# A change to a kernel

A Trainium2 kernel in raw Bass. Each change is traced through the code before it is run; then its result is given, and at the end why.

## The inputs

From the reference program:

~~~python
kernel_name = 'mk_adj_preln_d4_adj_r2_e67ba2'
~~~

The reference program's inputs, by name, type and shape:

~~~text
x: float32 [4096, 128]
adj: float32 [4096, 4096]
L0_gnn_W1: float32 [128, 256]
L0_gnn_b1: float32 [256]
L0_gnn_W2: float32 [256, 128]
L0_gnn_b2: float32 [128]
L1_gnn_beta: float32 [1]
L2_gnn_W: float32 [2, 128, 64]
L2_gnn_a_self: float32 [2, 64]
L2_gnn_a_neigh: float32 [2, 64]
L2_gnn_bias: float32 [128]
L3_gnn_W: float32 [4, 128, 128]
L3_gnn_a_src: float32 [4, 128]
L3_gnn_a_tgt: float32 [4, 128]
~~~

## The kernel

This version passes the check below. Parts that the changes do not touch are left out, as marked.

~~~python
from contextlib import ExitStack
import numpy as np
import concourse.bass as bass
import concourse.mybir as mybir
F32 = mybir.dt.float32
F16 = mybir.dt.float16
I32 = mybir.dt.int32
ALU = mybir.AluOpType
ACT = mybir.ActivationFunctionType
X_AXIS = mybir.AxisListType.X
P = 128
N = 4096
D = 128
HID = 256
NT = N // P
BANK = 512
TPB = BANK // P
NCH = N // BANK
NQ = 4
QT = NT // NQ
H2, DH2 = 2, 64
H3 = 4
# ... lines 23 to 35 left out
def ts(i, n):
    return slice(i * n, (i + 1) * n)
# ... lines 38 to 46 left out
def row_tiles(dram):
    return dram.rearrange("(t p) d -> p t d", p=P)
# ... lines 49 to 86 left out
def transpose_rows_pe(nc, pe, rows, banks, identity, done, taken, ready=None):
    for c in range(NCH):
        if c >= len(banks):
            pe.wait_ge(taken, c - len(banks) + 1)
        if ready is not None and c % (NCH // NQ) == 0:
            pe.wait_ge(ready, c // (NCH // NQ) + 1)
        for s in range(TPB):
            last = nc.tensor.transpose(banks[c % len(banks)][:, ts(s, P)], rows(c * TPB + s), identity)
        last.then_inc(done, 1)
# ... lines 96 to 105 left out
        def _(pool):
            pool.sem_clear(range(first, end))
X_IN = "".join(f"x_in{q} " for q in range(NQ))
def sems(nc, mem, phase, names):
    return {n: mem.enter_context(nc.semaphore(f"{phase}_{n}")) for n in names.split()}
def layer0_features(nc, g, x_dram):
    with ExitStack() as mem:
        x = mem.enter_context(nc.sbuf_tensor("l0_x", [P, NT, D], F32))
        sq = mem.enter_context(nc.sbuf_tensor("l0_sq", [P, NT, D], F32))
        mean, var, inv = (mem.enter_context(nc.sbuf_tensor(f"l0_{n}", [P, NT], F32)) for n in ("mean", "var", "inv"))
        s = sems(nc, mem, "l0", X_IN + "ident zeroed centered squared var std rows tangent norm2 norm chain")
        h = g.rows
        block = mem.enter_context(nc.Block())
        @block.sync
        def _(sp):
            load_rows(nc, sp, x, x_dram, s)
        @block.gpsimd
        def _(pool):
            nc.gpsimd.memset(g.ones[:, :], 1.0).then_inc(s["ident"], 1)
            nc.gpsimd.memset(g.identity[:, :], 0.0).then_inc(s["zeroed"], 1)
            pool.wait_ge(s["zeroed"], 1)
            nc.gpsimd.affine_select(out=g.identity[:, :], in_=g.identity[:, :], compare_op=ALU.not_equal,
                                    fill=1.0, base=0, pattern=[[-1, P]], channel_multiplier=1).then_inc(s["ident"], 1)
# ... lines 129 to 145 left out
        def _(act):
            layer_norm_act(nc, act, s, h, sq, var)
            squares_act(nc, act, s, "tangent", h, sq)
            act.wait_ge(s["norm2"], 1)
            nc.scalar.activation(var[:, :], var[:, :], ACT.Sqrt).then_inc(s["norm"], 1)
def layer0_aggregate(nc, g, adj, adj_t):
    GR = BANK // P
    NG = NT // GR
# ... lines 154 to 158 left out
    BANKS = 4
    with ExitStack() as mem:
        blk = [mem.enter_context(nc.sbuf_tensor(f"a_adj{c}", [P, GR, CHT * P], F32)) for c in range(NLOAD)]
        out = [mem.enter_context(nc.sbuf_tensor(f"a_out{c}", [P, STT, BANK], F32)) for c in range(SLOTS)]
        tp = [mem.enter_context(nc.psum_tensor(f"a_tp{b}", [P, BANK], F32)) for b in range(BANKS)]
        acc = mem.enter_context(nc.psum_tensor("a_acc", [P, BANK], F32))
# ... lines 165 to 167 left out
        block = mem.enter_context(nc.Block())
# ... lines 169 to 175 left out
        def _(sp):
            def load(grp, c):
                src = adj_v[grp] if isinstance(grp, int) else adj_v[bass.ds(grp, 1)].rearrange("o p s j -> (o p) s j")
                sp.dma_start(blk[c][:, :, :], src[:, :, ts(c, CHT * P)]).then_inc(loaded[c], 16)
            def stores(grp, c):
                for q in (2 * c, 2 * c + 1):
                    sp.wait_ge(s["multiplied"], grp * NT + (q + 1) * STT)
                    sp.dma_start(adj_t_v[q, :, :, columns(grp)], out[q % SLOTS][:, :, :]).then_inc(stored[q % SLOTS], 16)
            for c in range(NLOAD):
                load(0, c)
            with sp.Fori(0, NG - 1) as grp:
                for c in range(NLOAD):
                    stores(grp, c)
                    load(grp + 1, c)
            for c in range(NLOAD):
                stores(NG - 1, c)
            for c in range(SLOTS):
                sp.wait_ge(stored[c], 16 * NG * NST // SLOTS)
        @block.tensor
        def _(pe):
            def copied(grp, jt, ahead):
                return grp * (NT // 2) + (jt - ahead) // 2 + 1
            def group(grp, first):
                for jt in range(NT + 1):
                    if jt < NT:
# ... lines 201 to 204 left out
                        for r in range(GR):
                            last = nc.tensor.transpose(tp[jt % BANKS][:, ts(r, P)],
# ... lines 207 to 234 left out
        def _(act):
            copies(act, nc.scalar.copy, 0, s["copied_act"])
        @block.vector
        def _(dve):
            copies(dve, nc.vector.tensor_copy, 1, s["copied_dve"])
def layer0_combine(nc, g, w1, b1, w2, b2, x_dram, x1_dram):
    HM = HID // P
    with ExitStack() as mem:
        agg = mem.enter_context(nc.sbuf_tensor("c_agg", [P, NT, D], F32))
        sq = mem.enter_context(nc.sbuf_tensor("c_sq", [P, NT, D], F32))
        x = mem.enter_context(nc.sbuf_tensor("c_x", [P, NT, D], F32))
        w1_sb = mem.enter_context(nc.sbuf_tensor("c_w1", [P, HID], F32))
        w2_sb = mem.enter_context(nc.sbuf_tensor("c_w2", [P, HM, D], F32))
        b1_sb = mem.enter_context(nc.sbuf_tensor("c_b1", [P, HM], F32))
        b2_sb = mem.enter_context(nc.sbuf_tensor("c_b2", [P, 1, D], F32))
        hid = [[mem.enter_context(nc.sbuf_tensor(f"c_hid{b}{m}", [P, BANK], F32)) for m in range(HM)] for b in range(2)]
        mean, n, inv, e, cosh = (mem.enter_context(nc.sbuf_tensor(f"c_{k}", [P, NT], F32)) for k in ("mean", "n", "inv", "e", "cosh"))
        banks = [mem.enter_context(nc.psum_tensor(f"c_bank{b}", [P, BANK], F32)) for b in range(2 * HM)]
        mlp = [mem.enter_context(nc.psum_tensor(f"c_mlp{b}", [P, BANK], F32)) for b in range(2)]
# ... lines 254 to 257 left out
        block = mem.enter_context(nc.Block())
        @block.sync
        def _(sp):
            sp.dma_start(x[:, :, :], row_tiles(x_dram)).then_inc(s["x_in"], 16)
            sp.dma_start(w1_sb[:, :], w1).then_inc(s["weights"], 16)
            sp.dma_start(w2_sb[:, :, :], w2.rearrange("(m p) d -> p m d", p=P)).then_inc(s["weights"], 16)
            with nc.allow_non_contiguous_dma("two columns of biases"):
                sp.dma_start(b1_sb[:, :], b1.rearrange("(m p) -> p m", p=P)).then_inc(s["weights"], 16)
            sp.dma_start(b2_sb[:, 0, :], b2.partition_broadcast(P)).then_inc(s["weights"], 16)
            for q in range(NQ):
                sp.wait_ge(s["added"], (q + 1) * CPQ)
                sp.dma_start(row_tiles(x1_dram)[:, ts(q, QT), :], x[:, ts(q, QT), :]).then_inc(s["x_out"], 16)
            sp.wait_ge(s["x_out"], 16 * NQ)
        @block.tensor
        def _(pe):
# ... lines 273 to 283 left out
            def output(c):
# ... lines 285 to 287 left out
                for r in range(TPB):
                    for m in range(HM):
                        last = nc.tensor.matmul(mlp[c % 2][:, ts(r, D)], hid[c % 2][m][:, ts(r, P)], w2_sb[:, m, :],
# ... lines 291 to 329 left out
        def _(dve):
            link = Link(dve, s["chain"])
            for q in range(NQ):
                last = sum_squares_dve(nc, dve, s, q, 0, sq, n)
# ... lines 334 to 344 left out
            for q in range(NQ):
                last = sum_squares_dve(nc, dve, s, q, NQ, sq, n)
# ... lines 347 to 371 left out
            for c in range(NCH):
                dve.wait_ge(s["mlp"], c + 1)
                part = x[:, ts(c, TPB), :].rearrange("p t d -> p (t d)")
                nc.vector.tensor_tensor(part, mlp[c % 2][:, :], part, ALU.add).then_inc(s["added"], 1)
# ... lines 376 to 383 left out
def layer1_features(nc, g, beta, left_dram):
    with ExitStack() as mem:
        sq = mem.enter_context(nc.sbuf_tensor("f1_sq", [P, NT, D], F32))
        left = mem.enter_context(nc.sbuf_tensor("f1_left", [P, NT, 2, P], F16))
        n, log, inv = (mem.enter_context(nc.sbuf_tensor(f"f1_{k}", [P, NT], F32)) for k in ("n", "log", "inv"))
        half_beta, share, inv_step = (mem.enter_context(nc.sbuf_tensor(f"f1_{k}", [P, 1], F32))
                                      for k in ("half_beta", "share", "inv_step"))
        tp = [mem.enter_context(nc.psum_tensor(f"f1_tp{b}", [P, BANK], F32)) for b in range(4)]
        lp = [mem.enter_context(nc.psum_tensor(f"f1_lp{b}", [P, BANK], F32)) for b in range(4)]
# ... lines 393 to 395 left out
        block = mem.enter_context(nc.Block())
        @block.sync
        def _(sp):
            sp.dma_start(half_beta[:, :], beta.partition_broadcast(P)).then_inc(s["beta_in"], 16)
            for q in range(NQ):
                sp.wait_ge(s["low"], (q + 1) * (NCH // NQ))
                sp.dma_start(left_dram[:, ts(q, QT), :, :], left[:, ts(q, QT), :, :]).then_inc(s["left_out"], 16)
            sp.wait_ge(s["left_out"], 16 * NQ)
        @block.vector
        def _(dve):
            link = Link(dve, s["chain"])
            scale_dve(nc, dve, link, s, h, var)
            for q in range(NQ):
                last = sum_squares_dve(nc, dve, s, q, 0, sq, n)
# ... lines 410 to 435 left out
        def _(act):
            root_act(nc, act, s, var)
            squares_act(nc, act, s, "rows", h, sq)
            act.wait_ge(s["norm2"], 1)
            nc.scalar.activation(n[:, :], n[:, :], ACT.Sqrt).then_inc(s["norm"], 1)
            act.wait_ge(s["clamped"], 1)
            nc.scalar.activation(log[:, :], n[:, :], ACT.Ln).then_inc(s["log"], 1)
            for c in range(NCH):
                act.wait_ge(s["transposed"], c + 1)
                nc.scalar.copy(g.unit_hi[:, ts(c, BANK)], tp[c % 4][:, :]).then_inc(s["high"], 1)
                nc.scalar.activation(left[:, ts(c, TPB), 0, :], tp[c % 4][:, :].rearrange("p (t c) -> p t c", t=TPB),
                                     ACT.Identity, scale=share[:, :]).then_inc(s["high"], 1)
            transpose_rows_act(nc, act, lambda c: g.log_row[:, ts(c, BANK)], lp, s["spread"], s["spread_out"])
        @block.tensor
        def _(pe):
            transpose_rows_pe(nc, pe, lambda t: sq[:, t, :], tp, g.identity[:, :], s["transposed"], s["low"], s["unit"])
            pe.wait_ge(s["log"], 1)
            for c in range(NCH):
                if c >= len(lp):
                    pe.wait_ge(s["spread_out"], c - len(lp) + 1)
                for r in range(TPB):
                    t = c * TPB + r
                    last = nc.tensor.matmul(lp[c % len(lp)][:, ts(r, P)], log[:, t:t + 1].to_broadcast([P, P]),
                                            g.identity[:, :], start=True, stop=True)
                last.then_inc(s["spread"], 1)
def layer2_features(nc, g, x_dram, w, a_self, a_neigh):
    with ExitStack() as mem:
        x = mem.enter_context(nc.sbuf_tensor("f2_x", [P, NT, D], F32))
        sq = mem.enter_context(nc.sbuf_tensor("f2_sq", [P, NT, D], F32))
        h = mem.enter_context(nc.sbuf_tensor("f2_h", [P, NT, D], F32))
        h_t = mem.enter_context(nc.sbuf_tensor("f2_ht", [P, N], F32))
        mean, var = (mem.enter_context(nc.sbuf_tensor(f"f2_{k}", [P, NT], F32)) for k in ("mean", "var"))
        w_sb = mem.enter_context(nc.sbuf_tensor("f2_w", [P, D + H2], F32))
# ... lines 469 to 472 left out
        tp = [mem.enter_context(nc.psum_tensor(f"f2_tp{b}", [P, BANK], F32)) for b in range(4)]
# ... lines 474 to 476 left out
        block = mem.enter_context(nc.Block())
# ... lines 478 to 482 left out
        def _(sp):
            load_rows(nc, sp, x, x_dram, s)
            sp.dma_start(w_sb[:, 0:D].rearrange("p (h d) -> p h d", h=H2), w.rearrange("h f d -> f h d")).then_inc(s["w_in"], 16)
            sp.dma_start(a_sb[:, 0, :], a_self.rearrange("h d -> (h d)").partition_broadcast(P)).then_inc(s["w_in"], 16)
            sp.dma_start(a_sb[:, 1, :], a_neigh.rearrange("h d -> (h d)").partition_broadcast(P)).then_inc(s["w_in"], 16)
        @block.vector
        def _(dve):
            link = Link(dve, s["chain"])
            layer_norm_dve(nc, dve, link, s, x, h, sq, mean, var)
            dve.wait_ge(s["w_in"], 48)
            for k, dst in ((0, w_sb[:, D:D + H2]), (1, w_neigh[:, :])):
                link(nc.vector.tensor_tensor(wa[:, k, :], w_sb[:, 0:D], a_sb[:, k, :], ALU.mult))
                link(nc.vector.tensor_reduce(dst, wa[:, k, :].rearrange("p (h d) -> p h d", h=H2), X_AXIS, ALU.add))
            for k in range(H2):
                nc.vector.tensor_scalar(w_neigh_all[:, k, :], g.ones[:, :], w_neigh[:, k:k + 1], None,
                                        ALU.mult).then_inc(s["weights"], 1)
            dve.wait_ge(s["projected"], NCH)
            nc.vector.tensor_copy(g.self_col[:, :, :], ps_self[:, :, :])
            spread_out(dve, nc.vector.tensor_copy, 1, s["spread_dve"])
        @block.scalar
        def _(act):
            layer_norm_act(nc, act, s, h, sq, var)
            transpose_rows_act(nc, act, lambda c: h_t[:, ts(c, BANK)], tp, s["transposed"], s["copied"])
            transpose_rows_act(nc, act, lambda c: g.rows[:, ts(c, TPB), :].rearrange("p t d -> p (t d)"), tp,
                               s["projected"], s["projected_out"])
            spread_out(act, nc.scalar.copy, 0, s["spread_act"])
        @block.tensor
        def _(pe):
            transpose_rows_pe(nc, pe, lambda t: h[:, t, :], tp, g.identity[:, :], s["transposed"], s["copied"], s["rows"])
            pe.wait_ge(s["weights"], H2)
            for c in range(NCH):
# ... lines 514 to 516 left out
                for r in range(TPB):
                    t = c * TPB + r
                    nc.tensor.matmul(ps_self[:, t, :], h_t[:, ts(t, P)], w_sb[:, D:D + H2], start=True, stop=True)
                    last = nc.tensor.matmul(tp[c % 4][:, ts(r, P)], h_t[:, ts(t, P)], w_sb[:, 0:D], start=True, stop=True)
# ... lines 521 to 528 left out
def masked_attention(nc, g, layer, adj, x_dram, x_next_dram, bias=None, left_dram=None):
    heads = 1 if layer == 1 else H2
    UN = 4
    RT = UN // heads
# ... lines 533 to 535 left out
    TPN = 2 if layer == 1 else 4
    TB = NT // TPB
    EX = 1 if layer == 1 else 2
# ... lines 539 to 541 left out
    with ExitStack() as mem:
# ... lines 543 to 547 left out
        part = sb("part", [P, N])
# ... lines 549 to 553 left out
        inv = sb("inv", [P, 2, UN])
        spare = sb("spare", [P, 1])
        tp = [psum(f"tp{b}", [P, TPB, P]) for b in range(TPN)]
# ... lines 557 to 563 left out
        else:
            sums = sb("sums", [P, UN])
            val, low, bias_sb = sb("val", [P, RT, D]), sb("low", [P, RT, D]), sb("bias", [P, D])
# ... lines 567 to 569 left out
        block = mem.enter_context(nc.Block())
# ... lines 571 to 589 left out
        def _(sp):
            def load(k, slot):
                src = adj_v[k] if isinstance(k, int) else adj_v[bass.ds(k, 1)].rearrange("o p j -> (o p) j")
                sp.dma_start(adj_sb[slot][:, :], src).then_inc(adj_in[slot], 16)
            if layer == 2:
                sp.dma_start(bias_sb[:, :], bias.partition_broadcast(P)).then_inc(s["bias_in"], 16)
            def load_left(k, b):
                src = left_dram[:, k, :, :] if isinstance(k, int) else \
# ... lines 598 to 612 left out
        def _(pool):
            def load(r):
                pool.dma_start(xg[:, :, :], row_tile(x_dram, RT * r, RT)).then_inc(s["x_in"], 16)
            def store(r):
                pool.wait_ge(s["x_ready"], r + 1)
                pool.dma_start(row_tile(x_next_dram, RT * r, RT), xg[:, :, :]).then_inc(s["x_out"], 16)
                pool.wait_ge(s["x_out"], (r + 1) * 16)
            load(0)
            with pool.Fori(0, NR - 1) as r:
                store(r)
                load(r + 1)
            store(NR - 1)
        @block.tensor
        def _(pe):
            def products(k, r, u, c):
# ... lines 628 to 634 left out
                for part, (lhs, rhs) in enumerate(((hi, g.unit_hi), (hi, g.unit_lo), (lo, g.unit_hi))):
                    for q in range(2):
                        last = nc.tensor.matmul(ps_s[c % 2][:, ts(q, BANK)], lhs, rhs[:, ts(2 * c + q, BANK)],
                                                start=(part == 0), stop=(part == 2))
                last.then_inc(s["products"], 1)
            def transposes(k, u, b):
# ... lines 641 to 646 left out
                for r in range(TPB):
                    last = nc.tensor.transpose(tp[b % TPN][:, r, :], score[u % 2][:, ts(b * TPB + r, P)], g.identity[:, :])
                last.then_inc(s["transposed"], 1)
            def values(k, r, u, first, n):
# ... lines 651 to 660 left out
                for jt in range(half * NT // 2 + first, half * NT // 2 + first + n):
                    cols = slice(0, D) if layer == 1 else ts(pair, DH2)
# ... lines 663 to 666 left out
            def rows_back(r):
# ... lines 668 to 671 left out
                for t in range(RT):
                    last = nc.tensor.transpose(ps_rows[:, ts(t, P)], out_t[:, ts(t, P)], g.identity[:, :])
                last.then_inc(s["rows"], 1)
            def slot(k, r, u):
# ... lines 676 to 700 left out
        def _(act):
            def gate(k):
                if not live(k, NU):
                    return
                row = slice(k, k + 1) if isinstance(k, int) else bass.ds(k, 1)
# ... lines 706 to 709 left out
            def softmax(k, u, r):
# ... lines 711 to 715 left out
                for x in range(EX):
                    cols = score[u % 2][:, ts(x, N // EX)]
# ... lines 718 to 737 left out
            def elu_exp(r):
                if live(r, NR):
                    act.wait_ge(s["lowered"], r + 1)
                    nc.scalar.activation(low[:, :, :], low[:, :, :], ACT.Exp).then_inc(s["elu_exp"], 1)
            def slot(k, r, u):
# ... lines 743 to 754 left out
        def _(dve):
# ... lines 756 to 758 left out
            def invert(r):
                if live(r, NR):
                    dve.wait_ge(s["exped"], (r + 1) * UN * EX)
                    if EX == 2:
                        nc.vector.tensor_tensor(sums[:, :], total[:, 0, :], total[:, 1, :],
                                                ALU.add).then_inc(s["summed_up"], 1)
                        dve.wait_ge(s["summed_up"], r + 1)
                        nc.vector.reciprocal(inverse(r, slice(0, UN)), sums[:, :]).then_inc(s["inv"], 1)
                    else:
                        nc.vector.reciprocal(inverse(r, slice(0, UN)), total[:, 0, :]).then_inc(s["inv"], 1)
            def finish(r):
                if not live(r, NR):
                    return
                dve.wait_ge(s["x_in"], (r + 1) * 16)
                dve.wait_ge(s["inv"], r + 1)
                dve.wait_ge(s["rows"], r + 1)
                for t in range(RT):
                    for h in range(heads):
                        cols = slice(h * D // heads, (h + 1) * D // heads)
                        u = h * RT + t
                        rows = ps_rows[:, t * P + cols.start:t * P + cols.stop]
                        if layer == 1:
                            last = nc.vector.scalar_tensor_tensor(xg[:, t, cols], rows, inverse(r, slice(u, u + 1)), xg[:, t, cols],
                                                                  ALU.mult, ALU.add)
                        else:
                            last = nc.vector.scalar_tensor_tensor(val[:, t, cols], rows, inverse(r, slice(u, u + 1)), bias_sb[:, cols],
                                                                  ALU.mult, ALU.add)
                last.then_inc(s["rows_read"], 1)
                dve.wait_ge(s["rows_read"], r + 2)
                if layer == 1:
                    nc.vector.memset(spare[:, :], 0.0).then_inc(s["x_ready"], 1)
                else:
                    nc.vector.tensor_scalar(low[:, :, :], val[:, :, :], 0.0, None, ALU.min).then_inc(s["lowered"], 1)
            def finish_elu(r):
                if not live(r, NR):
                    return
                dve.wait_ge(s["elu_exp"], r + 1)
                nc.vector.scalar_tensor_tensor(val[:, :, :], val[:, :, :], 0.0, low[:, :, :],
                                               ALU.max, ALU.add).then_inc(s["valued"], 1)
                dve.wait_ge(s["valued"], r + 1)
                nc.vector.scalar_tensor_tensor(xg[:, :, :], val[:, :, :], -1.0, xg[:, :, :],
                                               ALU.add, ALU.add).then_inc(s["x_ready"], 1)
            def scores(k, r, u):
# ... lines 802 to 804 left out
                if layer == 1 or u < 2:
                    dve.wait_ge(adj_in[u % 2], (r * 2 + u // 2 + 1) * 16 if layer == 1 else (r + 1) * 16)
                    nc.vector.tensor_scalar(mask[:, :], mask[:, :], 1.0, g.mask_step[:, :] if layer == 1 else NEG,
                                            ALU.subtract, ALU.mult).then_inc(s["masks"], 1)
                if layer == 1:
                    dve.wait_ge(s["part_ready"], k + 1)
                    for c in range(NS):
                        dve.wait_ge(s["products"], k * NS + c + 1)
                        nc.vector.scalar_tensor_tensor(part[:, ts(c, SCH)], part[:, ts(c, SCH)], 1.0, ps_s[c % 2][:, :],
                                                       ALU.add, ALU.mult).then_inc(s["gated"], 1)
                    dve.wait_ge(s["gated"], (k + 1) * NS)
                    dve.wait_ge(s["masks"], k + 1)
                else:
                    h, col = u // 2, RT * r + u % 2
                    this = slice(col, col + 1) if isinstance(col, int) else bass.ds(col, 1)
                    if not (isinstance(k, int) and k == 0):
                        dve.wait_ge(s["masked"], k)
                    nc.vector.tensor_scalar(part[:, :], g.neigh_row[:, h, :],
                                            g.self_col[:, this, h], None, ALU.add).then_inc(s["gated"], 1)
                    dve.wait_ge(s["gated"], k + 1)
                    dve.wait_ge(s["masks"], RT * r + u % 2 + 1)
                if not (isinstance(k, int) and k < 2):
                    dve.wait_ge(s["transposed"], (k - 1) * TB)
                nc.vector.memset(spare[:, :], 0.0)
                nc.vector.tensor_tensor_reduce(out=score[u % 2][:, :], in0=part[:, :], in1=mask[:, :], scale=-1.0,
                                               scalar=HIGHEST, op0=ALU.add, op1=ALU.min,
                                               accum_out=neg_top[:, u:u + 1]).then_inc(s["masked"], 1)
                if layer == 1:
                    dve.wait_ge(s["masked"], k + 1)
                    nc.vector.tensor_scalar(top_step[:, u:u + 1], neg_top[:, u:u + 1], g.step[:, :], None,
                                            ALU.mult).then_inc(s["topped"], 1)
            def slot(k, r, u):
                if u == 1:
                    invert(r - 1)
# ... lines 839 to 846 left out
            rounds(dve, slot)
def layer3_features(nc, g, x_dram, w, a_src, a_tgt, proj_dram, src_dram):
    BUFS = 6
    with ExitStack() as mem:
        x = mem.enter_context(nc.sbuf_tensor("f3_x", [P, NT, D], F32))
        sq = mem.enter_context(nc.sbuf_tensor("f3_sq", [P, NT, D], F32))
        h = mem.enter_context(nc.sbuf_tensor("f3_h", [P, NT, D], F32))
        mean, var = (mem.enter_context(nc.sbuf_tensor(f"f3_{k}", [P, NT], F32)) for k in ("mean", "var"))
        w_sb = mem.enter_context(nc.sbuf_tensor("f3_w", [P, H3, D], F32))
        a_sb = mem.enter_context(nc.sbuf_tensor("f3_a", [P, 2, H3, D], F32))
        wa = mem.enter_context(nc.sbuf_tensor("f3_wa", [P, 2, H3, D], F32))
        w_a = mem.enter_context(nc.sbuf_tensor("f3_w_a", [P, 2, H3], F32))
        proj = [mem.enter_context(nc.sbuf_tensor(f"f3_proj{b}", [P, H3 * D], F32)) for b in range(BUFS)]
        src_cols = mem.enter_context(nc.sbuf_tensor("f3_src_cols", [P, H3, NT], F32))
        src = mem.enter_context(nc.sbuf_tensor("f3_src", [H3 * NT, P], F32))
        tp = [mem.enter_context(nc.psum_tensor(f"f3_tp{b}", [P, BANK], F32)) for b in range(4)]
        ps_score = mem.enter_context(nc.psum_tensor("f3_ps_score", [P, NT, 2, H3], F32))
        ps_src = mem.enter_context(nc.psum_tensor("f3_ps_src", [H3 * NT, P], F32))
        s = sems(nc, mem, "f3", X_IN + "w_in centered squared var std chain rows weights transposed copied scored "
                                "src_cols src_rows src_copied projected out_act out_dve src_stored")
        stored = [mem.enter_context(nc.semaphore(f"f3_stored{b}")) for b in range(BUFS)]
        def projections_out(eng, copy, odd, out):
            for t in range(odd, NT, 2):
# ... lines 870 to 872 left out
                copy(proj[t % BUFS][:, :], tp[t % 4][:, :]).then_inc(out, 1)
        block = mem.enter_context(nc.Block())
        @block.sync
        def _(sp):
            load_rows(nc, sp, x, x_dram, s)
            sp.dma_start(w_sb[:, :, :], w.rearrange("h f o -> f h o")).then_inc(s["w_in"], 16)
            for k, a in ((0, a_src), (1, a_tgt)):
                sp.dma_start(a_sb[:, k, :, :].rearrange("p h o -> p (h o)"),
                             a.rearrange("h o -> (h o)").partition_broadcast(P)).then_inc(s["w_in"], 16)
            for t in range(NT):
                sp.wait_ge((s["out_act"], s["out_dve"])[t % 2], t // 2 + 1)
                sp.dma_start(proj_dram[ts(t, P), :], proj[t % BUFS][:, :]).then_inc(stored[t % BUFS], 16)
            sp.wait_ge(s["src_copied"], 1)
            sp.dma_start(src_dram.rearrange("h (t p) -> (h t) p", p=P), src[:, :]).then_inc(s["src_stored"], 16)
            sp.wait_ge(s["src_stored"], 16)
            for b in range(BUFS):
                sp.wait_ge(stored[b], 16 * len(range(b, NT, BUFS)))
        @block.vector
        def _(dve):
# ... lines 892 to 894 left out
            for k in range(2):
                link(nc.vector.tensor_tensor(wa[:, k, :, :], w_sb[:, :, :], a_sb[:, k, :, :], ALU.mult))
                nc.vector.tensor_reduce(w_a[:, k, :], wa[:, k, :, :], X_AXIS, ALU.add).then_inc(s["weights"], 1)
# ... lines 898 to 901 left out
            nc.vector.tensor_scalar(g.tgt_sloped[:, :, :], targets, SLOPE, None, ALU.mult)
            dve.wait_ge(s["src_rows"], 1)
            nc.vector.tensor_copy(src[:, :], ps_src[:, :]).then_inc(s["src_copied"], 1)
            projections_out(dve, nc.vector.tensor_copy, 1, s["out_dve"])
        @block.scalar
        def _(act):
            layer_norm_act(nc, act, s, h, sq, var)
            transpose_rows_act(nc, act, lambda c: g.h_t[:, ts(c, BANK)], tp, s["transposed"], s["copied"])
            projections_out(act, nc.scalar.copy, 0, s["out_act"])
        @block.tensor
        def _(pe):
            transpose_rows_pe(nc, pe, lambda t: h[:, t, :], tp, g.identity[:, :], s["transposed"], s["copied"], s["rows"])
            pe.wait_ge(s["weights"], 2)
            pe.wait_ge(s["copied"], NCH)
            for t in range(NT):
                last = nc.tensor.matmul(ps_score[:, t, :, :].rearrange("p k h -> p (k h)"), g.h_t[:, ts(t, P)],
                                        w_a[:, :, :].rearrange("p k h -> p (k h)"), start=True, stop=True)
            last.then_inc(s["scored"], 1)
            pe.wait_ge(s["src_cols"], 1)
            nc.tensor.transpose(ps_src[:, :], src_cols[:, :, :].rearrange("p h t -> p (h t)"), g.identity[:, :]).then_inc(s["src_rows"], 1)
            for t in range(NT):
                if t >= 4:
# ... lines 924 to 947 stand in the diff
        proj_v = proj_dram.rearrange("(q t p) (h o) -> h q p t o", t=UN, p=P, h=H3)
        def heads_and_groups(eng, head):
            head(0, True)
            with eng.Fori(1, H3) as h:
                head(h, False)
        @block.sync
        def _(sp):
            def load(k, slot):
# ... lines 956 to 985 stand in the diff
                rows = proj_v[h, q] if isinstance(h, int) and isinstance(q, int) else \
                    proj_v[(slice(h, h + 1) if isinstance(h, int) else bass.ds(h, 1)),
                           (slice(q, q + 1) if isinstance(q, int) else bass.ds(q, 1))].rearrange("a b p t o -> (a b p) t o")
                pool.dma_start(v[:, slot, :, :], rows).then_inc(s["v_in"], 16)
# ... lines 990 to 995 stand in the diff
                pool.wait_ge(s["v_in"], g_at * 16)
                rows = proj_v[(slice(h, h + 1) if isinstance(h, int) else bass.ds(h, 1)),
                              bass.ds(q, 1)].rearrange("a b p t o -> (a b p) t o")
                pool.dma_start(v[:, bass.ds(q % 2, 1), :, :].rearrange("p a t o -> p (a t) o"), rows).then_inc(s["v_in"], 16)
            with pool.Fori(2, NG) as q:
                group(0, q)
            with pool.Fori(1, H3) as h:
                with pool.Fori(0, NG) as q:
                    group(h, q)
        @block.tensor
        def _(pe):
            def group(h, q, first_head, first_group):
                for u in range(UN):
                    k = h * NT + q * UN + u
                    begin = first_group and u == 0
                    pe.wait_ge(s["scaled"], k + 1)
                    for c in range(NCH):
                        if begin and not first_head:
                            pe.wait_ge(s["taken"], (h - 1) * NCH + c + 1)
                        if first_group:
                            mm = nc.tensor.matmul(ps[:, c, :], scaled[u][:, :], e[u][:, ts(c, BANK)],
                                                  start=begin, stop=False, skip_group_check=True)
                        else:
# ... lines 1019 to 1031 stand in the diff
                                     accum_out=total[:, u:u + 1]).then_inc(s["exped"], 1)
            def group(h, q, first_head, first_group):
                for u in range(UN):
# ... lines 1035 to 1085 stand in the diff
                    dve.wait_ge(adj_in[u % 2], (k // 2 + 1) * 16 if isinstance(k, int) else
                                (h * (NT // 2) + q * (UN // 2) + u // 2 + 1) * 16)
                    dve.wait_ge(s["sloped"], k + 1)
                    start = first_head and first_group
                    col = g.tgt[:, :, :].rearrange("p h t -> p (h t)")
                    col = col[:, k:k + 1] if start else col[:, bass.ds(k, 1)]
# ... lines 1092 to 1148 stand in the diff
    src = nc.dram_tensor("src", [H3, N], F32, kind="Internal").ap()
    left = nc.dram_tensor("left", [P, NT, 2, P], F16, kind="Internal").ap()
    x1, x2, x3 = (nc.dram_tensor(f"x{k}", [N, D], F32, kind="Internal").ap() for k in (1, 2, 3))
    first_sem = next_semaphore(nc)
    with ExitStack() as mem:
        g = Shared()
        g.identity = mem.enter_context(nc.sbuf_tensor("identity", [P, P], F32))
        g.ones = mem.enter_context(nc.sbuf_tensor("ones", [P, P], F32))
        with nc.sbuf_tensor("rows", [P, NT, D], F32) as rows, nc.sbuf_tensor("var", [P, NT], F32) as var:
            g.rows, g.var = rows, var
            layer0_features(nc, g, x)
            with nc.sbuf_tensor("agg_t", [P, N], F32) as agg_t:
                g.agg_t = agg_t
                layer0_aggregate(nc, g, adj, adj_t)
                layer0_combine(nc, g, w["L0_gnn_W1"], w["L0_gnn_b1"], w["L0_gnn_W2"], w["L0_gnn_b2"], x, x1)
            with ExitStack() as m1:
                g.unit_hi = m1.enter_context(nc.sbuf_tensor("unit_hi", [P, N], F16))
                g.unit_lo = m1.enter_context(nc.sbuf_tensor("unit_lo", [P, N], F16))
                g.log_row = m1.enter_context(nc.sbuf_tensor("log_row", [P, N], F32))
                g.half_log = m1.enter_context(nc.sbuf_tensor("half_log", [P, NT], F32))
                g.step = m1.enter_context(nc.sbuf_tensor("step", [P, 1], F32))
                g.neg_step = m1.enter_context(nc.sbuf_tensor("neg_step", [P, 1], F32))
                g.mask_step = m1.enter_context(nc.sbuf_tensor("mask_step", [P, 1], F32))
                layer1_features(nc, g, w["L1_gnn_beta"], left)
                masked_attention(nc, g, 1, adj, x1, x2, left_dram=left)
            clear_semaphores(nc, first_sem, next_semaphore(nc))
            with ExitStack() as m2:
                g.neigh_row = m2.enter_context(nc.sbuf_tensor("neigh_row", [P, H2, N], F32))
                g.self_col = m2.enter_context(nc.sbuf_tensor("self_col", [P, NT, H2], F32))
                layer2_features(nc, g, x2, w["L2_gnn_W"], w["L2_gnn_a_self"], w["L2_gnn_a_neigh"])
                masked_attention(nc, g, 2, adj, x2, x3, bias=w["L2_gnn_bias"])
# ... lines 1180 to 1189 stand in the diff
    import numpy as _np
    import concourse.bacc as _bacc
    from concourse import mybir as _mybir
    from concourse.bass_utils import run_bass_kernel_spmd as _run
    nc = _bacc.Bacc("TRN2", target_bir_lowering=False, num_devices=1)
    arrays, args = {}, {}
    for name in _INS:
        a = _np.ascontiguousarray(inputs[name])
        arrays[f"in_{name}_dram"] = a
        args[name] = nc.dram_tensor(f"in_{name}_dram", a.shape, _mybir.dt.from_np(a.dtype), kind="ExternalInput").ap()
    out = nc.dram_tensor("out_0_dram", (N, D), _mybir.dt.float32, kind="ExternalOutput").ap()
    build(nc, args["x"], args["adj"], args, out)
    r = _run(nc, [arrays], core_ids=[0])
    return r.results[0]["out_0_dram"]
~~~

## The check

Each version is built for the chip and then run in the instruction-level simulator with its race detector on. The run must end, and the outputs must be finite and agree with the reference within bounds. A version can fail by a data race, a semaphore race, a deadlock, NaN or inf, wrong values, a read of memory that it has not written, or a refusal by the build. The simulator fills memory that was never written with NaN and refuses most reads of bytes that still belong to an earlier tile.

## Change 1, to the kernel above

~~~diff
--- before.py
+++ after.py
@@ -924,24 +924,26 @@
                     pe.wait_ge((s["out_act"], s["out_dve"])[t % 2], (t - 4) // 2 + 1)
                 nc.tensor.matmul(tp[t % 4][:, :], g.h_t[:, ts(t, P)], w_sb[:, :, :].rearrange("p h o -> p (h o)"),
                                  start=True, stop=True).then_inc(s["projected"], 1)
-def layer3_attention(nc, g, adj_t, proj_dram, src_dram):
+def layer3_attention(nc, g, adj_t, proj_dram, src_dram, x_dram, out):
     UN = 4
     NG = NT // UN
+    PIECE = N // (NT // 2)
+    SRC_IN = 16 * NT // 2
     with ExitStack() as mem:
         src = mem.enter_context(nc.sbuf_tensor("e_src", [P, 2, N], F32))
         adj_sb = [mem.enter_context(nc.sbuf_tensor(f"e_adj{b}", [P, N], F32)) for b in range(2)]
         e = [mem.enter_context(nc.sbuf_tensor(f"e_e{b}", [P, N], F32)) for b in range(UN)]
         v = mem.enter_context(nc.sbuf_tensor("e_v", [P, 2, UN, D], F32))
         scaled = [mem.enter_context(nc.sbuf_tensor(f"e_scaled{b}", [P, D], F32)) for b in range(UN)]
-        val = mem.enter_context(nc.sbuf_tensor("e_val", [P, N], F32))
+        x = mem.enter_context(nc.sbuf_tensor("e_x", [P, NT, D], F32))
         low = mem.enter_context(nc.sbuf_tensor("e_low", [P, N], F32))
-        acc = g.acc
+        acc = mem.enter_context(nc.sbuf_tensor("e_acc", [P, N], F32))
         neg_top, total, inv = (mem.enter_context(nc.sbuf_tensor(f"e_{k}", [P, UN], F32))
                                     for k in ("neg_top", "total", "inv"))
         spare = mem.enter_context(nc.sbuf_tensor("e_spare", [P, 1], F32))
         ps = mem.enter_context(nc.psum_tensor("e_ps", [P, NCH, BANK], F32))
-        s = sems(nc, mem, "e", "src_in v_in sloped leaky masked exped inv scaled multiplied taken lowered elu_exp "
-                               "valued acc_ready")
+        s = sems(nc, mem, "e", "src0_in src_in v_in sloped leaky masked exped inv scaled multiplied taken lowered elu_exp "
+                               "acc_ready x_in turned x_ready x_out")
         adj_in = [mem.enter_context(nc.semaphore(f"e_adj_in{b}")) for b in range(2)]
         block = mem.enter_context(nc.Block())
         adj_v = adj_t.rearrange("(k p) i -> k p i", p=P)
@@ -956,30 +958,37 @@
                 src_ap = adj_v[k] if isinstance(k, int) else adj_v[bass.ds(k, 1)].rearrange("o p i -> (o p) i")
                 sp.dma_start(adj_sb[slot][:, :], src_ap).then_inc(adj_in[slot], 16)
             def load_src(h, slot):
-                row = src_dram[h:h + 1, :] if isinstance(h, int) else src_dram[bass.ds(h, 1), :]
-                sp.dma_start(src[:, slot, :], row.rearrange("o n -> (o n)").partition_broadcast(P)).then_inc(s["src_in"], 16)
+                sp.dma_start(src[:, slot, :], src_dram[h, :].partition_broadcast(P)).then_inc(s["src0_in"], 16)
+            def src_piece(h, m):
+                row = src_dram[h] if isinstance(h, int) else src_dram[bass.ds(h, 1), :].rearrange("o n -> (o n)")
+                slot = h % 2
+                to = src[:, slot, :] if isinstance(h, int) else src[:, bass.ds(slot, 1), :].rearrange("p o n -> p (o n)")
+                cols = slice(m * PIECE, (m + 1) * PIECE) if isinstance(m, int) else bass.ds(m * PIECE, PIECE)
+                sp.dma_start(to[:, cols], row[cols].partition_broadcast(P)).then_inc(s["src_in"], 16)
             load_src(0, 0)
             load(0, 0)
             load(1, 1)
-            sp.wait_ge(s["src_in"], 16)
-            load_src(1, 1)
-            for k in range(2, NT):
-                sp.wait_ge(s["masked"], k - 1)
-                load(k, k % 2)
+            src_piece(1, 0)
+            with sp.Fori(1, NT // 2) as m:
+                for b in range(2):
+                    sp.wait_ge(s["masked"], m * 2 + b - 1)
+                    load(m * 2 + b, b)
+                src_piece(1, m)
             def head(h, last):
-                if not last:
-                    sp.wait_ge(s["leaky"], h * NT)
-                    sp.wait_ge(s["src_in"], (h + 1) * 16)
-                    slots = src[:, bass.ds((h + 1) % 2, 1), :].rearrange("p o n -> p (o n)")
-                    sp.dma_start(slots, src_dram[bass.ds(h + 1, 1), :].rearrange("o n -> (o n)").partition_broadcast(P)
-                                 ).then_inc(s["src_in"], 16)
                 with sp.Fori(0, NT // 2) as m:
                     for b in range(2):
                         sp.wait_ge(s["masked"], h * NT + m * 2 + b - 1)
                         load(m * 2 + b, b)
+                    if not last:
+                        sp.wait_ge(s["leaky"], h * NT + 1)
+                        src_piece(h + 1, m)
             with sp.Fori(1, H3 - 1) as h:
                 head(h, False)
             head(H3 - 1, True)
+            for c in range(NCH):
+                sp.wait_ge(s["x_ready"], c + 1)
+                sp.dma_start(row_tiles(out)[:, ts(c, TPB), :], x[:, ts(c, TPB), :]).then_inc(s["x_out"], 16)
+            sp.wait_ge(s["x_out"], 16 * NCH)
         @block.gpsimd
         def _(pool):
             def load(h, q, slot):
@@ -990,6 +999,7 @@
             load(0, 0, 0)
             pool.wait_ge(s["v_in"], 16)
             load(0, 1, 1)
+            pool.dma_start(x[:, :, :], row_tiles(x_dram)).then_inc(s["x_in"], 16)
             def group(h, q):
                 g_at = h * NG + q
                 pool.wait_ge(s["scaled"], g_at * UN - UN)
@@ -1019,13 +1029,29 @@
                             mm = nc.tensor.matmul(ps[:, c, :], scaled[u][:, :], e[u][:, ts(c, BANK)],
                                                   start=False, stop=(u == UN - 1), skip_group_check=True)
                     mm.then_inc(s["multiplied"], 1)
+                    if first_group and u in (1, 2):
+                        for c in range((u - 1) * NCH // 2, u * NCH // 2):
+                            nc.tensor.matmul(ps[:, c, :], g.identity[:, :], g.h_t[:, ts(c, BANK)],
+                                             start=False, stop=False, skip_group_check=True)
             def head(h, first):
                 group(h, 0, first, True)
                 with pe.Fori(1, NG) as q:
                     group(h, q, first, False)
             heads_and_groups(pe, head)
+            for c in range(NCH):
+                pe.wait_ge(s["taken"], (H3 - 1) * NCH + c + 1)
+                pe.wait_ge(s["acc_ready"], H3 + c + 1)
+                for r in range(TPB):
+                    last = nc.tensor.transpose(ps[:, c, ts(r, P)], acc[:, ts(c * TPB + r, P)], g.identity[:, :])
+                last.then_inc(s["turned"], 1)
         @block.scalar
         def _(act):
+            def scale(h, q, k, u):
+                act.wait_ge(s["v_in"], (h * NG + q + 1) * 16)
+                act.wait_ge(s["inv"], k + 1)
+                rows = v[:, q % 2, u, :] if isinstance(q, int) else \
+                    v[:, bass.ds(q % 2, 1), u, :].rearrange("p o d -> p (o d)")
+                nc.scalar.activation(scaled[u][:, :], rows, ACT.Identity, scale=inv[:, u:u + 1]).then_inc(s["scaled"], 1)
             def softmax(k, u):
                 act.wait_ge(s["masked"], k + 1)
                 nc.scalar.activation(e[u][:, :], e[u][:, :], ACT.Exp, scale=-1.0, bias=neg_top[:, u:u + 1],
@@ -1035,51 +1061,61 @@
                     k = h * NT + q * UN + u
                     start = first_head and first_group
                     if first_group and u == 0:
-                        act.wait_ge(s["src_in"], (h + 1) * 16)
+                        if first_head:
+                            act.wait_ge(s["src0_in"], 16)
+                        else:
+                            act.wait_ge(s["src_in"], h * SRC_IN)
                     if not start:
                         act.wait_ge(s["multiplied"], k - UN + 1)
                     col = g.tgt_sloped[:, :, :].rearrange("p h t -> p (h t)")
                     col = col[:, k:k + 1] if start else col[:, bass.ds(k, 1)]
                     row = src[:, 0, :] if first_head else src[:, bass.ds(h % 2, 1), :].rearrange("p o n -> p (o n)")
                     nc.scalar.activation(e[u][:, :], row, ACT.Identity, scale=SLOPE, bias=col).then_inc(s["sloped"], 1)
+                    if u >= 2:
+                        scale(h, q, k - 2, u - 2)
+                    elif not start:
+                        if first_group:
+                            scale(h - 1, NG - 1, k - 2, u + 2)
+                        else:
+                            scale(h, q - 1, k - 2, u + 2)
                     if not (start and u == 0):
                         softmax(k - 1, (u - 1) % UN)
+                    if first_group and u == 1 and not first_head:
+                        act.wait_ge(s["acc_ready"], h)
+                        act.wait_ge(s["multiplied"], h * NT)
+                        for c in range(NCH):
+                            lower(c)
                     if first_group and u == UN - 1 and not first_head:
-                        elu_exp(h - 1)
-            def elu_exp(h):
-                act.wait_ge(s["lowered"], h + 1)
-                nc.scalar.activation(low[:, :], low[:, :], ACT.Exp).then_inc(s["elu_exp"], 1)
+                        act.wait_ge(s["lowered"], h * NCH)
+                        nc.scalar.activation(low[:, :], low[:, :], ACT.Exp, scale=-1.0).then_inc(s["elu_exp"], 1)
+            def lower(c):
+                nc.scalar.activation(low[:, ts(c, BANK)], ps[:, c, :], ACT.Relu, scale=-1.0).then_inc(s["lowered"], 1)
             def head(h, first):
                 group(h, 0, first, True)
                 with act.Fori(1, NG) as q:
                     group(h, q, first, False)
             heads_and_groups(act, head)
+            scale(H3 - 1, NG - 1, H3 * NT - 2, UN - 2)
             softmax(H3 * NT - 1, UN - 1)
-            elu_exp(H3 - 1)
+            scale(H3 - 1, NG - 1, H3 * NT - 1, UN - 1)
+            act.wait_ge(s["acc_ready"], H3)
+            act.wait_ge(s["multiplied"], H3 * NT)
+            for c in range(NCH + 1):
+                if c < NCH:
+                    lower(c)
+                if c:
+                    act.wait_ge(s["lowered"], (H3 - 1) * NCH + c)
+                    part = low[:, ts(c - 1, BANK)]
+                    nc.scalar.activation(part, part, ACT.Exp, scale=-1.0).then_inc(s["elu_exp"], 1)
         @block.vector
         def _(dve):
-            def scale(h, q, k, u):
+            def invert(k, u):
                 dve.wait_ge(s["exped"], k + 1)
                 nc.vector.reciprocal(inv[:, u:u + 1], total[:, u:u + 1]).then_inc(s["inv"], 1)
-                dve.wait_ge(s["v_in"], (h * NG + q + 1) * 16)
-                dve.wait_ge(s["inv"], k + 1)
-                rows = v[:, q % 2, u, :] if isinstance(q, int) else \
-                    v[:, bass.ds(q % 2, 1), u, :].rearrange("p o d -> p (o d)")
-                nc.vector.tensor_scalar(scaled[u][:, :], rows, inv[:, u:u + 1], None, ALU.mult).then_inc(s["scaled"], 1)
-            def take(h):
-                dve.wait_ge(s["multiplied"], (h + 1) * NT)
-                for c in range(NCH):
-                    nc.vector.tensor_tensor(val[:, ts(c, BANK)], ps[:, c, :], g.h_t[:, ts(c, BANK)],
-                                            ALU.add).then_inc(s["taken"], 1)
-            def lower(h):
-                dve.wait_ge(s["taken"], (h + 1) * NCH)
-                nc.vector.tensor_scalar(low[:, :], val[:, :], 0.0, None, ALU.min).then_inc(s["lowered"], 1)
-            def add_elu(h):
-                dve.wait_ge(s["elu_exp"], h + 1)
-                nc.vector.scalar_tensor_tensor(val[:, :], val[:, :], 0.0, low[:, :], ALU.max, ALU.add).then_inc(s["valued"], 1)
-                dve.wait_ge(s["valued"], h + 1)
-                dve.wait_ge(s["acc_ready"], h + 1)
-                nc.vector.scalar_tensor_tensor(acc[:, :], val[:, :], -1.0, acc[:, :], ALU.add, ALU.add).then_inc(s["acc_ready"], 1)
+            def take(h, c):
+                dve.wait_ge(s["lowered"], h * NCH + c + 1)
+                part = acc[:, ts(c, BANK)]
+                nc.vector.scalar_tensor_tensor(part, ps[:, c, :], 0.0, part, ALU.max, ALU.add).then_inc(s["taken"], 1)
             def group(h, q, first_head, first_group):
                 for u in range(UN):
                     k = h * NT + q * UN + u
@@ -1092,57 +1128,44 @@
                     row = src[:, 0, :] if first_head else src[:, bass.ds(h % 2, 1), :].rearrange("p o n -> p (o n)")
                     nc.vector.scalar_tensor_tensor(e[u][:, :], row, col, e[u][:, :], ALU.add, ALU.max).then_inc(s["leaky"], 1)
                     dve.wait_ge(s["leaky"], k + 1)
-                    boundary = first_group and not first_head
-                    if boundary and u == 1:
-                        take(h - 1)
-                    if boundary and u == 2:
-                        lower(h - 1)
                     if first_head and first_group and u == 0:
                         nc.vector.memset(spare[:, :], 0.0)
-                    elif u > 0:
-                        scale(h, q, k - 1, u - 1)
-                    elif first_group:
-                        scale(h - 1, NG - 1, k - 1, UN - 1)
                     else:
-                        scale(h, q - 1, k - 1, UN - 1)
+                        invert(k - 1, (u - 1) % UN)
                     nc.vector.tensor_tensor_reduce(out=e[u][:, :], in0=e[u][:, :], in1=adj_sb[u % 2][:, :], scale=-1.0,
                                                    scalar=HIGHEST, op0=ALU.add, op1=ALU.min,
                                                    accum_out=neg_top[:, u:u + 1]).then_inc(s["masked"], 1)
+                    if first_group and not first_head and u == 1:
+                        dve.wait_ge(s["acc_ready"], h)
+                        for c in range(NCH):
+                            take(h - 1, c)
                 if first_group and not first_head:
-                    add_elu(h - 1)
+                    dve.wait_ge(s["elu_exp"], h)
+                    dve.wait_ge(s["taken"], h * NCH)
+                    nc.vector.scalar_tensor_tensor(acc[:, :], low[:, :], -1.0, acc[:, :], ALU.add, ALU.add).then_inc(s["acc_ready"], 1)
             def head(h, first):
                 group(h, 0, first, True)
                 with dve.Fori(1, NG) as q:
                     group(h, q, first, False)
             nc.vector.memset(acc[:, :], 0.0).then_inc(s["acc_ready"], 1)
             heads_and_groups(dve, head)
-            scale(H3 - 1, NG - 1, H3 * NT - 1, UN - 1)
-            take(H3 - 1)
-            lower(H3 - 1)
-            add_elu(H3 - 1)
-def layer3_output(nc, g, x_dram, out):
-    with ExitStack() as mem:
-        x = mem.enter_context(nc.sbuf_tensor("o_x", [P, NT, D], F32))
-        tp = [mem.enter_context(nc.psum_tensor(f"o_tp{b}", [P, BANK], F32)) for b in range(4)]
-        s = sems(nc, mem, "o", "x_in transposed added x_out")
-        block = mem.enter_context(nc.Block())
-        @block.sync
-        def _(sp):
-            sp.dma_start(x[:, :, :], row_tiles(x_dram)).then_inc(s["x_in"], 16)
-            for c in range(NCH):
-                sp.wait_ge(s["added"], c + 1)
-                sp.dma_start(row_tiles(out)[:, ts(c, TPB), :], x[:, ts(c, TPB), :]).then_inc(s["x_out"], 16)
-            sp.wait_ge(s["x_out"], 16 * NCH)
-        @block.tensor
-        def _(pe):
-            transpose_rows_pe(nc, pe, lambda t: g.acc[:, ts(t, P)], tp, g.identity[:, :], s["transposed"], s["added"])
-        @block.vector
-        def _(dve):
+            invert(H3 * NT - 1, UN - 1)
+            dve.wait_ge(s["acc_ready"], H3)
             dve.wait_ge(s["x_in"], 16)
-            for c in range(NCH):
-                dve.wait_ge(s["transposed"], c + 1)
-                part = x[:, ts(c, TPB), :].rearrange("p t d -> p (t d)")
-                nc.vector.scalar_tensor_tensor(part, tp[c % 4][:, :], 1.0 / H3, part, ALU.mult, ALU.add).then_inc(s["added"], 1)
+            for c in range(NCH + 3):
+                if c < NCH:
+                    take(H3 - 1, c)
+                if 1 <= c <= NCH:
+                    dve.wait_ge(s["elu_exp"], H3 - 1 + c)
+                    dve.wait_ge(s["taken"], (H3 - 1) * NCH + c)
+                    part = acc[:, ts(c - 1, BANK)]
+                    nc.vector.scalar_tensor_tensor(part, low[:, ts(c - 1, BANK)], -1.0, part,
+                                                   ALU.add, ALU.add).then_inc(s["acc_ready"], 1)
+                if c >= 3:
+                    m = c - 3
+                    dve.wait_ge(s["turned"], m + 1)
+                    part = x[:, ts(m, TPB), :].rearrange("p t d -> p (t d)")
+                    nc.vector.scalar_tensor_tensor(part, ps[:, m, :], 1.0 / H3, part, ALU.mult, ALU.add).then_inc(s["x_ready"], 1)
 def build(nc, x, adj, w, out):
     adj_t = nc.dram_tensor("adj_t", [N, N], F32, kind="Internal").ap()
     proj = nc.dram_tensor("proj", [N, H3 * D], F32, kind="Internal").ap()
@@ -1180,10 +1203,8 @@
         g.h_t = mem.enter_context(nc.sbuf_tensor("h_t", [P, N], F32))
         g.tgt = mem.enter_context(nc.sbuf_tensor("tgt", [P, H3, NT], F32))
         g.tgt_sloped = mem.enter_context(nc.sbuf_tensor("tgt_sloped", [P, H3, NT], F32))
-        g.acc = mem.enter_context(nc.sbuf_tensor("acc", [P, N], F32))
         layer3_features(nc, g, x3, w["L3_gnn_W"], w["L3_gnn_a_src"], w["L3_gnn_a_tgt"], proj, src)
-        layer3_attention(nc, g, adj_t, proj, src)
-        layer3_output(nc, g, x3, out)
+        layer3_attention(nc, g, adj_t, proj, src, x3, out)
 _INS = ['x', 'adj', 'L0_gnn_W1', 'L0_gnn_b1', 'L0_gnn_W2', 'L0_gnn_b2', 'L1_gnn_beta', 'L2_gnn_W', 'L2_gnn_a_self',
         'L2_gnn_a_neigh', 'L2_gnn_bias', 'L3_gnn_W', 'L3_gnn_a_src', 'L3_gnn_a_tgt']
 def kernel(**inputs):
~~~

### Trace

1. Hunks in order, all in layer 3.
 - Allocations: `e_val` becomes `e_x`, `acc` becomes local `e_acc`. New semaphores are `src0_in`, `x_in`, `turned`, `x_ready`, `x_out`; `valued` goes.
 - SP: the row of the next head is loaded into `src` in 16 pieces of PIECE = 4096/16 = 256 columns, counted on `src_in`. Output stores are appended.
 - Pool: one DMA fills `x`.
 - PE: identity matmuls add `g.h_t` into `ps`. Final transposes write `ps`.
 - ACT: `scale` moves here, and `lower` reads `ps` with Relu.
 - DVE: `invert`, `take(h, c)`, and a chunked tail.
 - `layer3_output` and `g.acc` are removed.

2. Space. `e_x` has the 16 KiB of `e_val`, and `e_acc` the 16 KiB of `g.acc`. The attention total does not grow. `ps` is [P, 8, 512] fp32, all 8 banks, as before. Semaphores: the `e` list goes from 14 to 18 names, and the 4 of the `o` list are gone, so the sum is equal. The clearing helper is partly left out; its unseen lines are not judged.

3. Can another piece satisfy a `src_in` wait? SRC_IN = 16*32/2 = 256, which is 16 pieces of 16. Head 1: piece 0, then m = 1..15, gives 256. Pieces of head 2 follow `wait_ge(s["leaky"], h * NT + 1)` = 33. Leaky k=32 needs sloped 33, and that activation follows `wait_ge(s["src_in"], h * SRC_IN)` = 256. So no later piece is in flight at the wait. Head 3 needs 768 = 3*256 and no further piece exists. The first row in slot 0 has its own count, `src0_in` 16.

4. Do pieces overwrite live data? Head 2 pieces go to slot 0, read in head 0. Leaky 33 covers every DVE read up to k=31, and each of those followed its ACT read through `sloped`. Head 3 into slot 1 has 65 and the same argument.

5. Does SP hang on that leaky wait? In head h, m=0, it comes after loads 0 and 1 of the head, which need masked h*32-1 and h*32. Leaky k=h*32 needs adjacency tile 0, just loaded, and the row, fully issued in the prior head. No cycle. The prologue waits masked m*2+b-1: 1 and 2 for tiles 2 and 3, up to 30 for tile 31, the old numbers.

6. ACT steady state at k=10: wait multiplied 7, sloped 10, scale(8) with inv 9, softmax(9) with masked 10. DVE at k=10: leaky, invert(9) with exped 10, masked 10. invert(8) was done in DVE step 9, after softmax(8) in ACT step 9. PE 8 starts after scale(8); ACT step 11 asks multiplied 8, meaning PE 7. Everything points backwards.

7. Reuse in step 6. scale(8) writes `scaled[0]`, last read by PE 4; multiplied 7 covers PE 6. invert(9) overwrites `inv` column 1, read by scale(5). Does that rest on queue order alone? No: sloped 10 waited multiplied 7, so PE 6 had waited scaled 7, and DVE waits sloped 11. softmax(9) overwrites `total` column 1 read by reciprocal 5; ACT had waited inv 9. The ttr at 10 overwrites `neg_top` column 2 after exped 10, past softmax(6).

8. First trips: k=0 and k=1 in `start` issue no scale, k=2 issues scale(0), k=3 scale(1). Next group u=0: scale(h, q-1, k-2, 2), u=1 slot 3. Across heads, `scale(h - 1, NG - 1, ...)` picks `v` slot 7%2 = 1 and waits v_in h*8*16, right. Pool reuses a `v` slot after scaled g_at*4-4, which now comes from the true reader, ACT. One `v` load is in flight at a time.

9. Head boundary, h=1. ACT u=1: sloped 33, scale(31), softmax(32), then acc_ready 1 (the memset), multiplied 32, eight `lower`. PE 31 needs scaled 32, just issued. DVE u=1 issues masked 33 before taking, and its invert(32) needs softmax(32), which precedes the lowers. PE 32 needs scaled 33, issued at ACT u=2, and taken c+1. No ring closes.

10. Bank conflicts? take(h-1,c) waits lowered (h-1)*8+c+1, so DVE reads bank c after ACT left it, while ACT is at c+1 or later. PE opens bank c only after taken. The Trainium skill's PSUM page makes same-bank, same-quadrant accesses by two engines an error even for two reads; here each bank passes ACT, DVE, PE in turn.

11. Identity matmuls: after u=1 banks 0..3, after u=2 banks 4..7, `start=False`, in each head's first group. Every bank was started at u=0, so bits are set and `identity.T @ h_t` adds once per bank. MATMULs complete in program order (TensorE page), so multiplied h*32 covers them. Both operands are fp32 in SBUF.

12. Values. low = relu(-v), then exp(-low) = exp(min(v,0)); acc gains max(v,0), then low-1. This is ELU as before. The in-place Exp waits lowered h*8. DVE waits elu_exp h and taken h*8, then raises acc_ready to h+1. The next `lower` into `low` waits acc_ready h, so the previous read of `low` is over. take's read of `acc` waits it too.

13. ACT tail: scale(126), softmax(127), scale(127) with inv 128 from DVE's final invert. acc_ready 4 = memset plus heads 1..3. lowered runs 25..32; Exp of chunk c-1 waits 24+c; elu_exp goes 4..11. DVE waits 3+c for chunk c-1: c=1 gives 4, c=8 gives 11. taken 24+c covers take(c-1).

14. PE tail: chunk c waits taken 24+c+1 and acc_ready 5+c. Chunk 0 gets acc_ready 5 at DVE iteration 1, and DVE waits turned 1 at iteration 3. The last is acc_ready 12 at c=8, turned 8 at c=10. The transposes overwrite a bank whose last group ended with `stop=(u == UN - 1)`. Does any engine still read bank c? Both reads are behind taken.

15. Output: `x` is filled by Pool and read after x_in 16. Transposed tile c*4+r lands on `x` tile c*4+r, scaled by 1/4. SP waits x_ready c+1, then x_out 128. Each STT has at most one PSUM input. Relu from PSUM to SBUF is legal on ScalarE.

16. Builder forms: `row[cols]` and `to[:, cols]` apply a second runtime slice after one on h. Passing code slices at run time after a rearrange, and twice in one index; two chained slices and the added ACT registers cannot be settled from the page. The element offsets, h*4096 + m*256, are right.

17. Weighing: no fault was found. The riskiest new access is the triple use of each `ps` bank at head boundaries and in the tail, closed by `dve.wait_ge(s["lowered"], h * NCH + c + 1)` and PE's wait on `taken`. The remaining doubt is the builder's handling of chained runtime slices. A pass is expected.

Verdict before the run: it passes the check (chance of passing: 86 in 100).

### Result

The version passed the check.

## Why change 1 passed

A near version failed with a semaphore race:

~~~text
SemaphoreRace: Activation (I-7462) waits for semaphore $111 e_src_in >= 16, which can be met by SP (I-6951) (incremented it to 16) and also by SP (I-6954) (incremented it to 32): on hardware the wait may pass after either.
~~~

From that version to this one:

~~~diff
--- before.py
+++ after.py
@@ -943,5 +943,5 @@
         spare = mem.enter_context(nc.sbuf_tensor("e_spare", [P, 1], F32))
         ps = mem.enter_context(nc.psum_tensor("e_ps", [P, NCH, BANK], F32))
-        s = sems(nc, mem, "e", "src_in v_in sloped leaky masked exped inv scaled multiplied taken lowered elu_exp "
+        s = sems(nc, mem, "e", "src0_in src_in v_in sloped leaky masked exped inv scaled multiplied taken lowered elu_exp "
                                "acc_ready x_in turned x_ready x_out")
         adj_in = [mem.enter_context(nc.semaphore(f"e_adj_in{b}")) for b in range(2)]
@@ -959,5 +959,5 @@
                 sp.dma_start(adj_sb[slot][:, :], src_ap).then_inc(adj_in[slot], 16)
             def load_src(h, slot):
-                sp.dma_start(src[:, slot, :], src_dram[h, :].partition_broadcast(P)).then_inc(s["src_in"], 16)
+                sp.dma_start(src[:, slot, :], src_dram[h, :].partition_broadcast(P)).then_inc(s["src0_in"], 16)
             def src_piece(h, m):
                 row = src_dram[h] if isinstance(h, int) else src_dram[bass.ds(h, 1), :].rearrange("o n -> (o n)")
@@ -981,5 +981,5 @@
                         load(m * 2 + b, b)
                     if not last:
-                        sp.wait_ge(s["leaky"], h * NT)
+                        sp.wait_ge(s["leaky"], h * NT + 1)
                         src_piece(h + 1, m)
             with sp.Fori(1, H3 - 1) as h:
@@ -1062,5 +1062,8 @@
                     start = first_head and first_group
                     if first_group and u == 0:
-                        act.wait_ge(s["src_in"], 16 + h * SRC_IN)
+                        if first_head:
+                            act.wait_ge(s["src0_in"], 16)
+                        else:
+                            act.wait_ge(s["src_in"], h * SRC_IN)
                     if not start:
                         act.wait_ge(s["multiplied"], k - UN + 1)
~~~

The easiest place to break is the count on which ACT waits for a row of `src`. In the near version `load_src(0, 0)` and `src_piece(1, 0)` both raised `src_in`, to 16 and then 32, with no wait between them on SP. At h=0, ACT's `wait_ge(s["src_in"], 16 + h * SRC_IN)` asked for 16. The message names exactly that: `e_src_in >= 16`, met at 16 or at 32.

Here the first row counts on `src0_in`, which nothing else raises, and heads 1 to 3 wait for 256, 512 and 768 on `src_in`.

The other changed wait keeps those later totals exact. With `leaky` at `h * NT` = 32, only tile 31 need be done, so SP could issue a piece of head 2 before ACT had passed its wait for head 1. `h * NT + 1` = 33 needs the leaky step of tile 32, whose `sloped` comes after ACT's wait. That second gap follows from the code; the message does not show it.

The deciding rule is in the message: a wait must not be satisfiable by different increments that nothing orders; so among DMA increments, as here, one that it does not count must be ordered after the wait or after the increments that it counts. The Trainium skill's DMA page gives the chip side: with two DMAs in flight on one semaphore, early engine completions of the second can fill the count of the first.

The trace in hindsight. The forecast was right. Step 3 decided it: `src0_in` separate, 16 pieces of 16 making 256, and `leaky` 33 holding back the next head's pieces until ACT has passed its wait. The separate `src0_in` and the `leaky` 33 are what separate this version from the near one; the near one had the 16 pieces too. Steps 9, 10, 13 and 14 recount correctly for the shared `ps` banks: lowered 25 to 32, elu_exp 4 to 11, acc_ready 5 to 12, turned 1 to 8. Step 16 left the chained runtime slices and the ACT registers open; the pass settles that the builder takes them. Step 2 left the clearing helper unjudged because its lines are not printed.

To carry over. When one DMA load is split into pieces issued ahead, check that each increment that a wait on their semaphore does not count is ordered after that wait or after the increments that it counts. The wait that releases the next batch must itself follow the consumer's wait or the increments which that wait counts, and an unordered first load that is waited for alone needs its own semaphore.
